# A change to a kernel

A Trainium2 kernel in raw Bass. Each change is traced through the code before it is run; then its result is given, and at the end why.

## The inputs

From the reference program:

~~~python
kernel_name = 'mk_xattn_ffn_d1_seqx_r4_db7af0'
~~~

The reference program's inputs, by name, type and shape:

~~~text
x: float32 [8, 256, 256]
ctx_1024: float32 [8, 77, 256]
itok_BxS_0_1023: int32 [8, 256]
itok_BxS2_0_2047: int32 [8, 77]
L0_xattn_q1_w: float32 [256, 256]
L0_xattn_q2_w: float32 [256, 256]
L0_xattn_kv1_w: float32 [512, 256]
L0_xattn_kv2_w: float32 [512, 256]
L0_xattn_proj_w: float32 [256, 256]
L0_xattn_proj_b: float32 [256]
L0_xattn_norm_w: float32 [256]
L0_xattn_lambda_1: float32 [1, 16, 1, 1]
L0_xattn_lambda_2: float32 [1, 16, 1, 1]
L0_ffn_gate_w: float32 [8, 256]
L0_ffn_gate_up_proj: float32 [8, 2048, 256]
L0_ffn_down_proj: float32 [8, 256, 1024]
~~~

## The kernel

This version passes the check below. Parts that the changes do not touch are left out, as marked.

~~~python
from contextlib import ExitStack
import numpy as np
import concourse.bass as bass
from concourse import mybir
F32 = mybir.dt.float32
BF16 = mybir.dt.bfloat16
F16 = mybir.dt.float16
I32 = mybir.dt.int32
U32 = mybir.dt.uint32
ALU = mybir.AluOpType
ACT = mybir.ActivationFunctionType
AX = mybir.AxisListType
P = 128
B, S, D = 8, 256, 256
SK = 77
H, HD = 16, 16
E, FF = 8, 1024
T = B * S
TT = T // P
TPB = S // P
KC = D // P
# ... lines 22 to 25 left out
NTP = NS * SUB
# ... lines 27 to 30 left out
BG = B // 2
KW = BG * SK
W1N, W2N = KC * 2 * FF, FC * D
EW = 2 * (W1N + W2N)
# ... lines 35 to 45 left out
JL = 4
# ... lines 47 to 49 left out
def moe_attention_kernel(nc, x, ctxT, wqT, wkT, wvT, projT, proj_b, norm_w, lam1, lam2, gateT, w1, w2, out):
    ctx = ExitStack()
    with ctx:
        def sb(name, shape, dt):
            return ctx.enter_context(nc.sbuf_tensor(name, shape, dt))
        def sem(name):
            return ctx.enter_context(nc.semaphore(name))
# ... lines 57 to 75 left out
        big = carver(late, 3 * EW)
        att = carver(FB[:, :], 3072)
        setup = carver(tail, EW)
        qst = [big(H * S, BF16).rearrange("p (h q) -> p h q", h=H) for _ in range(2)]
        kst = [big(H * 2 * SK, BF16).rearrange("p (h n) -> p h n", h=H) for _ in range(2)]
        VWP = H * VW + 16
        vp = big(B * VWP).rearrange("p (b n) -> p b n", b=B)
        wq_sb = big(KC * 2 * D).rearrange("p (k n) -> p k n", k=KC)
        bias_bc = big(D)
        gate_sb = big(KC * E).rearrange("p (k n) -> p k n", k=KC)
        bn = big(TPB * 2 * 6).rearrange("p (w t n) -> p w t n", w=2, t=TPB)
        mv = big(TPB * 2 * 2).rearrange("p (w t n) -> p w t n", w=2, t=TPB)
        veps = big(TPB * 3).rearrange("p (w t) -> p w t", w=3)
        rstd = big(TPB * 3).rearrange("p (w t) -> p w t", w=3)
        big(36)
        x2 = big(TPB * D).rearrange("p (t n) -> p t n", t=TPB)
        xmid = big(TPB * D).rearrange("p (t n) -> p t n", t=TPB)
        x2s = big(TPB * 2 * D, BF16).rearrange("p (t s n) -> p t s n", t=TPB, s=2)
        ql = big(4 * S, BF16).rearrange("p (m n) -> p m n", m=4)
        pj_sb = big(KC * D).rearrange("p (k n) -> p k n", k=KC)
        ots = big(4 * 512).rearrange("p (g n) -> p g n", g=4)
        xa = big(TPB * D).rearrange("p (t n) -> p t n", t=TPB)
        xd = big(TPB * D).rearrange("p (t n) -> p t n", t=TPB)
        mT = big(S, BF16)
        o_ab = big(TPB * 2 * D).rearrange("p (t a n) -> p t a n", t=TPB, a=2)
        o_sb = o_ab[:, :, 0, :]
        mx = big(TPB * 2 * H).rearrange("p (t a h) -> p t a h", t=TPB, a=2)
        mneg = big(TPB * 2 * 2 * H, BF16).rearrange("p (t a s h) -> p t a s h", t=TPB, s=2, a=2)
# ... lines 104 to 109 stand in the diff
        xnT = att(KC * S).rearrange("p (k n) -> p k n", k=KC)
        qh = att(4 * S, BF16).rearrange("p (m n) -> p m n", m=4)
        wk_sb = setup(KC * 2 * D).rearrange("p (k n) -> p k n", k=KC)
        wv_sb = setup(KC * D).rearrange("p (k n) -> p k n", k=KC)
        ctx_sb = setup(KC * B * SK).rearrange("p (k n) -> p k n", k=KC)
        kh = [setup(4 * KW, BF16).rearrange("p (m n) -> p m n", m=4) for _ in range(2)]
        kl = [setup(4 * KW, BF16).rearrange("p (m n) -> p m n", m=4) for _ in range(2)]
        after = carver(tail, 2 * W1N)
        oT, x2T, sq_junk = after(KC * P), after(KC * P), after(D)
# ... lines 119 to 158 left out
        r_past, r_here, r_left = (rt(NS * E).rearrange("p (i e) -> p i e", e=E) for _ in range(3))
        r_last = rt(E)
        r_exf, r_lenf = rt(NS), rt(NS)
        ffb = carver(FB[:, :], 13312)
        xg = [ffb(2 * D, BF16) for _ in range(2)]
        xgT = [ffb(4 * CAP, BF16).rearrange("p (c n) -> p c n", c=4) for _ in range(2)]
        hid = [ffb(CAP) for _ in range(2)]
        hT = [ffb(2 * CAP, BF16).rearrange("p (s n) -> p s n", s=2) for _ in range(3)]
        yT = ffb(KC * CAP).rearrange("p (k n) -> p k n", k=KC)
# ... lines 168 to 173 stand in the diff
        r_idx = te(FB[:, 7424:7424 + 2 * TT * E].bitcast(U32))
        banks = ctx.enter_context(nc.psum_tensor("bank", [P, 8, 512], F32))
        bank = [banks[:, i, :] for i in range(8)]
        sc_bank, st_bank, v_bank, ot_bank = bank[0:2], bank[2:4], bank[4:6], bank[4]
        k_bank = [bank[0:4], [*bank[4:6], *bank[2:4]]]
        A5, A6, A7 = bank[5], bank[6], bank[7]
        up_bank, turn_bank = [bank[0:2], bank[2:4]], bank[7]
        first_bank = bank[6], bank[7], bank[5], bank[0]
        def turned_bank(n):
            return turn_bank if n < 2 * NS - 1 else bank[0]
        def y_bank(s, kc):
            return bank[4 + (KC * s + kc) % 3]
        QROWS = 3 * HD + 2
        qd = [nc.dram_tensor(f"q_parts{p}", [2, QROWS, H, S], BF16, kind="Internal").ap() for p in range(2)]
        kd = [nc.dram_tensor(f"k_parts{n}", [2, 3 * HD, H, KW], BF16, kind="Internal").ap() for n in range(2)]
        xs = nc.dram_tensor("x_parts", [T + SUB * P, 2 * D], BF16, kind="Internal").ap()
# ... lines 190 to 233 left out
        o_ready = sem("o_ready")
# ... lines 235 to 237 left out
        otr_mm = sem("otr_mm")
        oT_ready = sem("oT_ready")
        pj_mm = sem("pj_mm")
        xd_in = sem("xd_in")
        xm1_ready = sem("xm1_ready")
        xm_ready = sem("xm_ready")
        ln2_stats = sem("ln2_stats")
        ln2_var = sem("ln2_var")
        ln2_rstd = sem("ln2_rstd")
# ... lines 247 to 252 stand in the diff
        top_ready = sem("top_ready")
        lg_ready = sem("lg_ready")
        w_hi = sem("w_hi")
        w_lo = sem("w_lo")
        route_d = sem("route_d")
        route_a = sem("route_a")
        route_m = sem("route_m")
        route_t = sem("route_t")
# ... lines 261 to 291 left out
        late_hi = sem("late_hi")
        neg_ready = sem("neg_ready")
        diff_mm = sem("diff_mm")
        diff_ready = sem("diff_ready")
        late_lo = sem("late_lo")
        y_out = [sem(f"y_out{p}") for p in range(2)]
        xg_in = [sem(f"xg_in{p}") for p in range(2)]
        xg_first = [sem(f"xg_first{p}") for p in range(2)]
        block = ctx.enter_context(nc.Block())
# ... lines 301 to 326 stand in the diff
        PE_END = (("X2", Z), ("DT", Z + 2), ("DT", Z + 3), ("X2", Z + 1), ("LG", Z), ("OT", Z + 2), ("PJ", Z + 2), ("OT", Z + 3), ("LG", Z + 1),
                  ("PJ", Z + 3), ("X2", Z + 2), ("X2", Z + 3), ("LG", Z + 2), ("LG", Z + 3))
        ACT_END = (("C2", Z), ("XH", Z), ("XH", Z + 1), ("SQ", Z + 2), ("OC", Z + 2), ("C2", Z + 1), ("SQ", Z + 3), ("OC", Z + 3), ("C2", Z + 2),
                   ("XH", Z + 2), ("C2", Z + 3), ("XH", Z + 3))
        DVE_END = (("N2", Z + 1), ("XL", Z), ("DV", Z + 2), ("DV", Z + 3), ("LC", Z), ("P1", Z + 2), ("P2", Z + 2), ("LC", Z + 1), ("P1", Z + 3),
                   ("P2", Z + 3), ("XL", Z + 1), ("N2", Z + 2), ("N2", Z + 3), ("XL", Z + 2), ("LC", Z + 2), ("XL", Z + 3), ("LC", Z + 3))
        END_BANK = {("X2", Z + 1): 0, ("LG", Z): 1, ("PJ", Z + 3): 0, ("LG", Z + 1): 4, ("OT", Z + 3): 6, ("X2", Z + 2): 5, ("LG", Z + 2): 2,
                    ("X2", Z + 3): 6, ("LG", Z + 3): 1}
        def bank_no(kind, n):
            return END_BANK.get((kind, n), {"OT": 5, "PJ": 7, "X2": 7, "LG": 5}[kind])
        def steps(plan, end=None):
            rest = []
            for b in range(B + 3):
                for kind, i, ahead in plan:
                    if FIRST.get(kind, 0) <= b + ahead < B:
                        if end is None or b < B:
# ... lines 343 to 355 left out
        def score_group(g):
            u, t = g // 2, g % 2
            return t, range(3 * u, min(3 * u + 3, H))
# ... lines 359 to 374 left out
        def x2T_of(n):
            return oT if n == TT - 1 else x2T
# ... lines 377 to 381 left out
        def _(sp):
            def load_x(b):
                if b > 1:
                    sp.wait_ge(xn_ready, 2 * b if b > 2 else 2)
                sp.dma_start(xd if b == 1 else xa, x[b * S:(b + 1) * S, :].rearrange("(t p) n -> p t n", p=P)).then_inc(x1_in if b == 1 else xa_in, 16)
# ... lines 387 to 405 left out
            def load_late(j):
                n, at = LATE[j]
                if j < LSTG:
                    sp.wait_ge(pv_mm, H * B)
# ... lines 410 to 416 left out
            def stack_out(dst, r, parts, a, done):
                rows = dst[a, r * HD:(r + 1) * HD].rearrange("d (j half) n -> j d (half n)", half=2)
                src = parts[:, 2 * a:2 * a + 2, :].rearrange("p m n -> p (m n)")
                sp.dma_start(rows, src).then_inc(done, 16)
# ... lines 421 to 430 left out
            def keys_in(b, half):
                heads = slice(half * H // 2, (half + 1) * H // 2)
                if b >= 2:
                    sp.wait_ge(st_mm, H * (b - 2) + (half + 1) * H // 2)
# ... lines 435 to 438 left out
            def queries_in(b, half):
                heads = slice(half * H // 2, (half + 1) * H // 2)
# ... lines 441 to 443 left out
            def shifts(b):
                sp.wait_ge(mT_ready, b + 1)
                for a in range(2):
                    sp.dma_start(qst[b % 2][64 * a + 48:64 * a + 50, :, :], mT[2 * H * a:2 * H * (a + 1), :]).then_inc(m_in, 16)
# ... lines 448 to 491 left out
            for i in range(SUB):
                sp.dma_start(xs[T + i * P:T + (i + 1) * P, :], o_sb[:, 0, :].bitcast(BF16)).then_inc(pads_out, 16)
                sp.dma_start(out[T + i * P:T + (i + 1) * P, :], o_sb[:, 0, :]).then_inc(pads_out, 16)
            sp.wait_ge(kd_out[1], 16 * 6)
            for kind, i, b in steps(SP_PLAN):
                r = b * S + i * P
                if kind == "QI":
                    keys_in(b, i)
                    queries_in(b, i)
                if kind == "QOH":
                    queries_out(b, i)
                if kind == "QOL":
                    queries_lo_out(b, i)
                if kind == "XA":
                    load_x(b)
                if kind == "SH":
                    shifts(b)
                if kind == "XD":
                    sp.wait_ge(*((xm1_ready, TPB * b) if b > 0 else (xn_ready, 2 * TPB)))
                    sp.dma_start(xd, x[b * S:(b + 1) * S, :].rearrange("(t p) n -> p t n", p=P)).then_inc(xd_in, 16)
                if kind == "OO":
                    sp.wait_ge(xm_ready, TPB * b + i + 1)
                    sp.dma_start(out[r:r + P, :], xmid[:, i, :]).then_inc(xm_out[i], 16)
                if kind == "XD" and b == B - 1:
                    for j in range(LSTG):
# ... lines 517 to 522 stand in the diff
            for n in range(EARLY * NCH, len(ATT)):
                park_piece(n)
            def turn_tile(s, i):
                c = SUB * s + i
                sp.wait_ge(xg_in[c % 2], 16 * (c // 2))
                if s >= 2:
                    sp.wait_ge(g_mm, FC * (s - 1))
                sp.dma_start(xgT[s % 2][:, :, i * P:(i + 1) * P], xg[c % 2].rearrange("p (k f) -> p k f", k=4), transpose=True).then_inc(xg_turned[c % 2], 16)
            def park_in():
# ... lines 532 to 547 left out
        def _(pool):
            pool_count = [0]
            def step(ins, n=pool_count):
                ins.then_inc(pool_step, 1)
                n[0] += 1
                pool.wait_ge(pool_step, n[0])
# ... lines 554 to 557 left out
            def lo_part(n, quarter):
# ... lines 559 to 561 left out
                nc.gpsimd.tensor_tensor(lo[:, c], stage[n % STG][:, c], hi[:, c], ALU.subtract).then_inc(w_lo, 1)
            def routing_constants():
                pool.wait_ge(v_ready, B)
# ... lines 565 to 570 left out
                nc.gpsimd.tensor_scalar(r_centred, r_iota, 1.0, -MIDDLE, ALU.mult, ALU.add).then_inc(rconst_ready, 1)
# ... lines 572 to 580 left out
            def add_epsilon(w, t, src, src_sem, k, mul, eps, done):
                pool.wait_ge(src_sem, k + 1)
                nc.gpsimd.tensor_scalar(veps[:, w, t:t + 1], src, mul, eps, ALU.mult, ALU.add).then_inc(done, 1)
            def inverse_root(w, t, src_sem, k, done):
                pool.wait_ge(src_sem, k + 1)
                nc.gpsimd.tensor_tensor(rstd[:, w, t:t + 1], veps[:, w, t:t + 1], negh[:, 0:1], ALU.pow).then_inc(done, 1)
# ... lines 587 to 593 left out
            for k in range(KC):
                pool.dma_start(pj_sb[:, k, :], projT[k * P:(k + 1) * P, :]).then_inc(smalls_in, 16)
                pool.dma_start(gate_sb[:, k, :], gateT[k * P:(k + 1) * P, :]).then_inc(smalls_in, 16)
# ... lines 597 to 611 left out
            for kind, i, b in steps(POOL_PLAN):
                if kind == "RS":
                    add_epsilon(0, i, mv[:, 0, i, 1:2], ln1_stats, TPB * b + i, 1.0, 1e-5, ln1_var)
                    inverse_root(0, i, ln1_var, TPB * b + i, ln1_rstd)
                if kind == "RM":
                    add_epsilon(2, i, sumsq[:, i:i + 1], ss_ready, TPB * b + i, 1.0 / D, 1e-6, rms_var)
# ... lines 618 to 623 left out
            for i in range(TPB):
                pool.wait_ge(xm_out[i], 16 * B)
                pool.wait_ge(x2_out[i], 16 * B)
            pool.wait_ge(route_a, 1)
            step(nc.gpsimd.tensor_scalar(r_sum, r_exp, 1.0, None, ALU.add))
# ... lines 629 to 631 left out
            nc.gpsimd.tensor_tensor(r_wl, r_w, r_wh, ALU.subtract).then_inc(parts_ready, 1)
# ... lines 633 to 641 left out
            def scatter(c):
# ... lines 643 to 646 left out
                pool.indirect_dma_start(out=out, out_offset=bass.IndirectOffsetOnAxis(ap=slot_tok[:, c:c + 1].bitcast(U32), axis=0),
                                        in_=result_tile(c), in_offset=None, compute_op=ALU.add).then_inc(y_out[c % 2], 16)
# ... lines 649 to 668 left out
        def _(act):
            def hi_part(n):
                act.wait_ge(stage_in[n % STG], 16 * (n // STG + 1))
                if n == EARLY * NCH:
                    act.wait_ge(v_ready, B)
# ... lines 674 to 685 left out
            def mt_copy(b):
# ... lines 687 to 689 left out
                nc.scalar.activation(mT[0:64, :], A6[0:64, 0:S // 2].bitcast(BF16), ACT.Copy).then_inc(mT_ready, 1)
            def exp(b, h):
                n = b * H + h
# ... lines 693 to 696 left out
            def ots_copy(b, g):
                act.wait_ge(pv_mm, H * b + 4 * g + 4)
# ... lines 699 to 701 left out
            def square(n, i):
                act.wait_ge(o_ready, n + 1)
                if n > 0:
                    act.wait_ge(ss_ready, n)
                nc.scalar.activation(sq_junk, o_sb[:, i, :], ACT.Square, accum_out=sumsq[:, i:i + 1]).then_inc(ss_ready, 1)
            def oT_copy(n):
                act.wait_ge(otr_mm, n + 1)
                if n > 0:
                    act.wait_ge(pj_mm, n)
                nc.scalar.activation(oT, bank[bank_no("OT", n)][:, 0:KC * P], ACT.Copy).then_inc(oT_ready, 1)
            def x2_hi(b, i):
# ... lines 713 to 721 stand in the diff
                    act.wait_ge(lg_mm, n)
                nc.scalar.activation(x2T_of(n), bank[bank_no("X2", n)][:, 0:KC * P], ACT.Copy).then_inc(x2T_ready, 1)
            def keys_hi(n, m):
                act.wait_ge(kv_mm, 4 * n + m + 1)
                nc.scalar.activation(kh[n][:, m, :], k_bank[n][m][:, 0:KW], ACT.Copy, scale=SCALE).then_inc(kh_ready, 1)
            def values(b):
                act.wait_ge(v_mm, b + 1)
                if b == 0:
                    act.wait_ge(vp_ready, 1)
                v = vp[0:SK, b, 0:H * VW].rearrange("p (h d) -> p h d", h=H)[:, :, 0:HD]
                nc.scalar.activation(v, v_bank[b % 2][0:SK, 0:D].rearrange("p (h d) -> p h d", h=H), ACT.Copy).then_inc(v_ready, 1)
# ... lines 733 to 753 left out
            for a in range(2):
                act.dma_start(qst[0][64 * a + 48:64 * a + 50, :, :], mT[2 * H * a:2 * H * (a + 1), :]).then_inc(m_in, 16)
# ... lines 756 to 763 left out
            def difference(j):
                act.wait_ge(diff_mm, j + 1)
                nc.scalar.activation(late_parts(j)[1], bank[(3, 4)[j % 2]][:, :], ACT.Copy).then_inc(diff_ready, 1)
            keys_written(act)
            for kind, i, b in steps(ACT_PLAN, ACT_END):
# ... lines 769 to 773 left out
                if kind == "OS":
                    ots_copy(b, i)
                if kind == "XC":
                    xnT_copy(b)
                if kind == "QH":
# ... lines 779 to 781 left out
                if kind == "SQ":
                    square(n, i)
                if kind == "OC":
                    oT_copy(n)
                if kind == "XH":
                    x2_hi(b, i)
                if kind == "C2":
                    x2T_copy(n)
                if kind == "H" and piece_of(b, i) is not None:
# ... lines 791 to 837 left out
        def _(dve):
            count = [0]
            def step(ins):
                count[0] += 1
                ins.then_inc(dve_step, 1)
                dve.wait_ge(dve_step, count[0])
# ... lines 844 to 852 left out
            def ln1_norm(b):
                for t in range(TPB):
# ... lines 855 to 857 left out
                    nc.vector.tensor_scalar(xn[:, t, :], x_of(b)[:, t, :], mv[:, 0, t, 0:1], rstd[:, 0, t:t + 1],
                                            ALU.subtract, ALU.mult).then_inc(xn_ready, 1)
            for n in range(3):
                nc.vector.memset(bank[n][:, (462, 462, 308)[n]:512], 0.0).then_inc(bank_ready, 1)
# ... lines 862 to 864 left out
            nc.vector.memset(o_sb[:, 0, :], 0.0).then_inc(zero_ready, 1)
            def keys_lo(n, m):
                dve.wait_ge(kh_ready, 4 * n + m + 1)
                nc.vector.scalar_tensor_tensor(out=kl[n][:, m, :], in0=k_bank[n][m][:, 0:KW], scalar=SCALE, in1=kh[n][:, m, :],
                                               op0=ALU.mult, op1=ALU.subtract).then_inc(kl_ready, 1)
# ... lines 870 to 875 left out
            nc.vector.memset(vp[:, :, 0:H * VW].rearrange("p b (h d) -> p b h d", h=H)[:, :, :, HD], 1.0).then_inc(vp_ready, 1)
            nc.vector.memset(vp[:, :, H * VW:VWP], 1.0).then_inc(vp_ready, 1)
            keys_lo(0, 3)
            ln1_stats_of(1)
            def q_lo(b, a):
                dve.wait_ge(qh_ready, 2 * b + a + 1)
                m = slice(2 * a, 2 * a + 2)
                nc.vector.tensor_tensor(ql[:, m, :].rearrange("p m n -> p (m n)"), (A6, A7)[a][:, :], qh[:, m, :].rearrange("p m n -> p (m n)"),
                                        ALU.subtract).then_inc(ql_ready, 1)
            def maxima(b, g):
# ... lines 886 to 888 left out
                nc.vector.tensor_reduce(mx[:, t, :, heads[0]:heads[0] + k].rearrange("p a h -> p h a"),
                                        sc_bank[g % 2][:, 0:2 * SK * k].rearrange("p (h a k) -> p h a k", a=2, k=SK), AX.X, ALU.max).then_inc(mx_ready, 1)
            def negate(b):
# ... lines 892 to 894 left out
                src = mx.rearrange("p t a h -> p (t a) h")
                hi, lo = (mneg.rearrange("p t a s h -> p (t a) s h")[:, :, k, :] for k in range(2))
                step(nc.vector.tensor_scalar(hi, src, -1.0, None, ALU.mult))
                nc.vector.scalar_tensor_tensor(out=lo, in0=src, scalar=-1.0, in1=hi,
                                               op0=ALU.mult, op1=ALU.subtract).then_inc(mneg_ready, 1)
# ... lines 900 to 903 left out
                keys_lo(1, m)
            ln1_stats_of(2)
            ln1_norm(2)
            q_lo(1, 0)
            q_lo(1, 1)
            for g in range(12):
                maxima(0, g)
            negate(0)
            ln1_stats_of(3)
# ... lines 913 to 918 stand in the diff
            q_lo(2, 0)
            for kind, i, b in steps(DVE_PLAN, DVE_END):
                n = TPB * b + i
                if kind == "LS":
                    ln1_stats_of(b)
                if kind == "LN":
                    ln1_norm(b)
                if kind == "QL":
                    q_lo(b, i)
                if kind == "MX":
                    maxima(b, i)
                if kind == "NEG":
                    negate(b)
                if kind == "DV":
# ... lines 933 to 936 left out
                    u = u.rearrange("p a (h d) -> p a h d", h=H)
                    step(nc.vector.reciprocal(rc, u[:, :, :, HD]))
                    step(nc.vector.tensor_tensor(rc[:, 1, :], rc[:, 1, :], lams[:, 2, :], ALU.mult))
                    if n - 1 > 0:
                        dve.wait_ge(pj_mm, n - 1)
                    step(nc.vector.tensor_tensor(o_ab[:, i].rearrange("p a (h d) -> p a h d", h=H), u[:, :, :, 0:HD],
                                                 rc.unsqueeze(3).broadcast_to([P, 2, H, HD]), ALU.mult))
                    nc.vector.tensor_tensor(o_sb[:, i, :], o_ab[:, i, 0, :], o_ab[:, i, 1, :], ALU.add).then_inc(o_ready, 1)
                if kind == "P1":
                    dve.wait_ge(pj_mm, n + 1)
# ... lines 947 to 950 left out
                    nc.vector.scalar_tensor_tensor(out=xmid[:, i, :], in0=bank[bank_no("PJ", n)][:, 0:D], scalar=rstd[:, 2, i:i + 1], in1=xd[:, i, :],
                                                   op0=ALU.mult, op1=ALU.add).then_inc(xm1_ready, 1)
                if kind == "P2":
                    dve.wait_ge(xm1_ready, n + 1)
                    nc.vector.tensor_tensor(xmid[:, i, :], xmid[:, i, :], bias_bc, ALU.add).then_inc(xm_ready, 1)
                    dve.wait_ge(xm_ready, n + 1)
                    step(nc.vector.bn_stats(bn[:, 1, i, :], xmid[:, i, :]))
                    nc.vector.bn_aggr(mv[:, 1, i, :], bn[:, 1, i, :]).then_inc(ln2_stats, 1)
# ... lines 959 to 965 stand in the diff
                if kind == "XL":
                    dve.wait_ge(x2h_ready, n + 1)
                    nc.vector.tensor_tensor(x2s[:, i, 1, :], x2[:, i, :], x2s[:, i, 0, :], ALU.subtract).then_inc(x2l_ready, 1)
                if kind == "LC":
                    if n == TT - 5:
                        keys_written(dve)
                        dve.wait_ge(v_ready, B)
                        nc.vector.tensor_scalar(nident, identf[:, :], -1.0, None, ALU.mult).then_inc(neg_ready, 1)
                        dve.wait_ge(rconst_ready, 8 + len(CANDS))
                        nc.vector.tensor_copy(r_cols, r_iota[:, 0:NTP].unsqueeze(2).broadcast_to([P, NTP, JL]))
                        nc.vector.tensor_copy(r_places, r_centred.unsqueeze(2).broadcast_to([P, P, JL]))
                        for c in range(2):
                            g = slice(c * TT // JL, (c + 1) * TT // JL)
# ... lines 979 to 984 stand in the diff
            def bc(v, n):
                return v.unsqueeze(2).broadcast_to([P, v.shape[1], n])
            dve.wait_ge(lg_ready, TT)
            dve.wait_ge(rconst_ready, 8 + len(CANDS))
            chosen = r_idx[:, :, 0:2].rearrange("p t c -> p c t").unsqueeze(3).broadcast_to([P, 2, TT, E])
            step(nc.vector.tensor_tensor(r_oh, r_rank.unsqueeze(1).unsqueeze(1).broadcast_to([P, 2, TT, E]), chosen, ALU.is_equal))
            nc.vector.tensor_tensor(r_mask, r_oh[:, 0], r_oh[:, 1], ALU.add).then_inc(route_m, 1)
            nc.vector.tensor_tensor(r_diff, r_max[:, :, 1], r_max[:, :, 0], ALU.subtract).then_inc(route_d, 1)
            dve.wait_ge(route_mm, 1)
            flat = lambda v: v.rearrange("p e t -> p (e t)")
            step(nc.vector.tensor_tensor_scan(flat(r_inc), flat(r_reset), bank[1][:, 0:P], 0.0, ALU.mult, ALU.add))
            step(nc.vector.tensor_tensor(flat(r_slot), flat(r_inc), bank[0][:, 0:P], ALU.add))
# ... lines 997 to 999 left out
            step(nc.vector.tensor_reduce(r_extra, r_over, AX.X, ALU.add))
            step(nc.vector.tensor_reduce(r_fits, r_extra, AX.X, ALU.add))
            step(nc.vector.tensor_scalar(r_fits, r_fits, float(NS - E), None, ALU.is_le))
            step(nc.vector.tensor_tensor(r_extra, r_extra, bc(r_fits, E), ALU.mult))
            step(nc.vector.tensor_reduce(r_nt, r_extra.rearrange("p j e -> p e j"), AX.X, ALU.max))
            step(nc.vector.tensor_scalar(r_nt, r_nt, 1.0, None, ALU.add))
            step(nc.vector.tensor_tensor_scan(r_end, r_one8, r_nt, 0.0, ALU.mult, ALU.add))
            step(nc.vector.reciprocal(r_inv, r_nt))
            step(nc.vector.tensor_tensor(r_inv, r_inc[:, :, TT - 1], r_inv, ALU.mult))
            step(nc.vector.tensor_scalar(r_sizei, r_inv, 1.0, float(CAP), ALU.add, ALU.min))
            step(nc.vector.tensor_copy(r_size, r_sizei))
            step(nc.vector.reciprocal(r_inv, r_size))
            step(nc.vector.tensor_tensor(r_start, r_end, r_nt, ALU.subtract))
            step(nc.vector.tensor_scalar(r_base, r_start, float(CAP), -MIDDLE, ALU.mult, ALU.add))
            step(nc.vector.tensor_scalar(r_gap, r_size, -1.0, float(CAP), ALU.mult, ALU.add))
            step(nc.vector.scalar_tensor_tensor(out=r_part, in0=r_slot, scalar=0.25, in1=bc(r_inv, TT), op0=ALU.add, op1=ALU.mult))
            step(nc.vector.tensor_scalar(r_parti, r_part, -0.5, None, ALU.add))
            step(nc.vector.tensor_tensor(r_part, r_parti, bc(r_gap, TT), ALU.mult))
            step(nc.vector.tensor_tensor(r_slot, r_slot, bc(r_base, TT), ALU.add))
            step(nc.vector.tensor_tensor(r_slot, r_slot, r_part, ALU.add))
            step(nc.vector.tensor_tensor(r_key, r_oh, r_slot.rearrange("p e t -> p t e").unsqueeze(1).broadcast_to([P, 2, TT, E]), ALU.mult))
            step(nc.vector.tensor_reduce(r_sl.rearrange("p (c t) -> p c t", c=2), r_key, AX.X, ALU.add))
            halves = lambda v: v.rearrange("p (g j) -> p g j", j=JL)
            step(nc.vector.tensor_scalar(r_tilei, r_sl, 1.0 / P, None, ALU.mult))
            step(nc.vector.tensor_copy(r_tile, halves(r_tilei)))
            step(nc.vector.scalar_tensor_tensor(out=r_pos, in0=r_tile, scalar=-float(P), in1=halves(r_sl), op0=ALU.mult, op1=ALU.add))
# ... lines 1026 to 1035 left out
            toks = bank[2][:, 0:NTP]
            step(nc.vector.scalar_tensor_tensor(out=r_free, in0=toks, scalar=0.0, in1=r_pad, op0=ALU.is_equal, op1=ALU.mult))
            nc.vector.scalar_tensor_tensor(out=slot_tok[:, :], in0=toks, scalar=-1.0, in1=r_free, op0=ALU.add, op1=ALU.add).then_inc(idx_ready, 1)
            dve.wait_ge(parts_ready, 1)
            for q in range(RG):
                g = slice(q * G, (q + 1) * G)
                for k, v in ((1, halves(r_wh)), (2, halves(r_wl))):
# ... lines 1043 to 1046 left out
            step(nc.vector.tensor_reduce(r_exf, r_past, AX.X, ALU.add))
            step(nc.vector.tensor_scalar(slot_at[:, 0:NS], r_exf[0:1, :], float(E - 1), float(EW), ALU.min, ALU.mult))
            step(nc.vector.tensor_tensor(r_here, slot_no, every(r_start), ALU.is_ge))
            step(nc.vector.tensor_tensor(r_here, r_here, r_past, ALU.subtract))
            step(nc.vector.tensor_tensor(r_last, r_start, r_size, ALU.mult))
            step(nc.vector.tensor_tensor(r_last, r_last, r_inc[:, :, TT - 1], ALU.add))
            step(nc.vector.tensor_tensor(r_left, slot_no, every(r_size), ALU.mult))
            step(nc.vector.tensor_tensor(r_left, every(r_last), r_left, ALU.subtract))
            step(nc.vector.tensor_tensor(r_left, r_left, every(r_size), ALU.min))
            step(nc.vector.tensor_tensor(r_left, r_left, r_here, ALU.mult))
            step(nc.vector.tensor_reduce(r_lenf, r_left, AX.X, ALU.add))
            nc.vector.tensor_scalar(slot_at[:, NS:2 * NS], r_lenf[0:1, :], 1.0, float(CAP), ALU.max, ALU.min).then_inc(slots_ready, 1)
            dve.wait_ge(route_mm, 3)
            step(nc.vector.tensor_copy(r_tab.rearrange("p k n -> p (k n)"), bank[1][:, 0:2 * NTP]))
            nc.vector.tensor_tensor(slot_w[:, :], r_tab[:, 0, :], r_tab[:, 1, :], ALU.add).then_inc(w_ready, 1)
# ... lines 1062 to 1068 left out
            def hidden_lo(k):
                dve.wait_ge(hi_ready, k + 1)
                nc.vector.tensor_tensor(hT[k % 3][:, 1, :], hid[k % 2], hT[k % 3][:, 0, :], ALU.subtract).then_inc(lo_ready, 1)
# ... lines 1072 to 1076 left out
            def result(c):
# ... lines 1078 to 1084 left out
                turned = turned_bank(c // 2)[:, c % 2 * D:(c % 2 + 1) * D]
                nc.vector.tensor_scalar(result_tile(c), turned, slot_w[:, c:c + 1], None, ALU.mult).then_inc(y_ready, 1)
            def late_lo_part(j):
                dve.wait_ge(late_hi, j + 1)
                hi, lo = late_parts(j)
                nc.vector.tensor_tensor(lo, late_stage[j % LSTG], hi, ALU.subtract).then_inc(late_lo, 1)
# ... lines 1091 to 1111 left out
        def _(pe):
            taken = {n: None for n in range(8)}
            def bank_for(n, sem_name, value):
                if taken[n]:
                    pe.wait_ge(*taken[n])
                taken[n] = (sem_name, value)
                return bank[n]
            pe.wait_ge(const_ready, 1)
            def transposed_x(b):
                pe.wait_ge(xn_ready, TPB * (b + 1))
                A = bank_for(6, xnT_ready, b + 1)
                for k in range(KC):
                    for t in range(TPB):
                        ins = nc.tensor.transpose(A[:, k * S + t * P:k * S + (t + 1) * P], xn[:, t, k * P:(k + 1) * P], identf[:, :])
                ins.then_inc(xt_mm, 1)
            def queries(b, a):
                pe.wait_ge(wq_in, 16 * KC)
                pe.wait_ge(xnT_ready, b + 1)
                A = bank_for(6 + a, ql_ready, 2 * b + a + 1)
                for half in range(2):
                    m = 2 * a + half
                    for k in range(KC):
                        ins = nc.tensor.matmul(A[:, half * S:(half + 1) * S], wq_sb[:, k, m * P:(m + 1) * P], xnT[:, k, :],
                                               start=(k == 0), stop=(k == KC - 1))
                ins.then_inc(q_mm, 1)
            def scores_for_max(b, g):
# ... lines 1138 to 1147 left out
                for n, h in enumerate(heads):
                    ins = nc.tensor.matmul(sc_bank[g % 2][:, 2 * SK * n:2 * SK * (n + 1)], qst[b % 2][:, h, t * P:(t + 1) * P], kst[b % 2][:, h, :],
                                           start=True, stop=True)
                ins.then_inc(sc_mm, 1)
            def transposed_max(b):
                pe.wait_ge(mneg_ready, b + 1)
                A = bank_for(6, mT_ready, b + 1)
                for t in range(TPB):
                    ins = nc.tensor.transpose(A[0:64, t * 64:(t + 1) * 64].bitcast(BF16), mneg[:, t].rearrange("p a s h -> p (a s h)"), ident[:, :])
                ins.then_inc(mt_mm, 1)
            def scores(b, h):
                n = H * b + h
# ... lines 1160 to 1164 left out
                for a in range(2):
                    ins = nc.tensor.matmul(st_bank[h % 2][0:SK, a * S:(a + 1) * S], kst[b % 2][:, h, a * SK:(a + 1) * SK], qst[b % 2][:, h, :],
                                           start=True, stop=True)
                ins.then_inc(st_mm, 1)
            def weighted_values(b, g):
                n = 4 * b + g
                if n == 0:
                    pe.wait_ge(v_ready, B)
# ... lines 1173 to 1176 left out
                for i in range(4):
                    h = 4 * g + i
                    nc.tensor.matmul(ot_bank[32 * i:32 * i + 32, :], vp[0:SK, b, h * VW:h * VW + 32], pr[(4 * n + i) % 8][0:SK, :],
                                     start=True, stop=True).then_inc(pv_mm, 1)
            def heads_to_tokens(n, i):
                pe.wait_ge(ots_ready, 4 * (n // TPB) + 4)
                for a in range(2):
                    A = bank_for((2 if n == TT - 1 else 5) + a, o_ready, n + 1)
                    for g in range(4):
# ... lines 1186 to 1199 stand in the diff
                ins.then_inc(done, 1)
            transposed_x(0)
            pe.wait_ge(bank_ready, 3)
            pe.wait_ge(kvw_in, 16 * KC)
            pe.wait_ge(ctx_in, 16 * KC)
            def keys(n):
                for m in range(4):
                    if n == 1 and m >= 2:
                        pe.wait_ge(kl_ready, m + 1)
                    for k in range(KC):
                        ins = nc.tensor.matmul(k_bank[n][m][:, 0:KW], wk_sb[:, k, m * P:(m + 1) * P], ctx_sb[:, k, n * KW:(n + 1) * KW],
                                               start=(k == 0), stop=(k == KC - 1))
                    ins.then_inc(kv_mm, 1)
            def values(b):
# ... lines 1214 to 1219 left out
                for k in range(KC):
                    ins = nc.tensor.matmul(v_bank[b % 2][0:SK, 0:D], ctx_sb[:, k, b * SK:(b + 1) * SK], wv_sb[:, k, :],
                                           start=(k == 0), stop=(k == KC - 1))
                ins.then_inc(v_mm, 1)
# ... lines 1224 to 1255 left out
            def differences(n):
                for j in range(unit[0], unit[0] + n):
                    if j == 0:
                        pe.wait_ge(neg_ready, 1)
                        pe.wait_ge(o_ready, TT)
                        pe.wait_ge(lg_ready, TT - 2)
                        pe.wait_ge(ots_ready, 4 * B)
# ... lines 1263 to 1265 left out
                    to = bank[(3, 4)[j % 2]][:, :]
# ... lines 1267 to 1269 left out
            for kind, i, b in steps(PE_PLAN, PE_END):
                n = TPB * b + i
                if (kind, n) == PE_END[0]:
                    taken.update({0: (mx_ready, 12 * B), 1: (mx_ready, 12 * B), 2: (p_ready, H * B), 3: (p_ready, H * B), 4: (ots_ready, 4 * B)})
                if kind == "S":
                    scores(b, i)
                if kind == "PV":
                    weighted_values(b, i)
                if kind == "XT":
                    transposed_x(b)
                if kind == "Q":
                    queries(b, i)
                if kind == "SC":
                    scores_for_max(b, i)
                if kind == "MT":
                    transposed_max(b)
# ... lines 1286 to 1298 stand in the diff
                _, v = nc.values_load_multi_w_load_instructions(slot_at[0:1, :], engines=[pe.engine], min_val=0, max_val=(E - 1) * EW,
                                                                skip_runtime_bounds_check_because=clamped)
                return v[0:NS], [nc.s_assert_within(n, 1, CAP, skip_runtime_bounds_check_because=clamped) for n in v[NS:2 * NS]]
            def set_length(s):
                pe.move_shape([long[s % 2]], [[(1, length[s])]])
            differences(UNITS[0])
            pe.wait_ge(route_m, 1)
            mask = r_mask.rearrange("p t e -> p e t")
            nc.tensor.matmul(bank[0][:, 0:P], r_before, mask, start=True, stop=True)
            nc.tensor.matmul(bank[1][:, 0:P], r_ones, mask, start=True, stop=True).then_inc(route_mm, 1)
            differences(UNITS[1])
            for j in range(2 * TT):
# ... lines 1311 to 1315 left out
                ins = nc.tensor.matmul(bank[2][:, 0:NTP], oneh[:, g, :, o], rtab[:, g, 0, :, o], start=(j == 0), stop=(j == 2 * TT - 1))
            ins.then_inc(route_mm, 1)
            differences(UNITS[3])
            for j in range(2 * TT):
# ... lines 1320 to 1322 left out
                ins = nc.tensor.matmul(bank[1][:, 0:2 * NTP], oneh[:, g, :, o], rtab[:, g, 1:3, :, o].rearrange("p k n -> p (k n)"),
                                       start=(j == 0), stop=(j == 2 * TT - 1))
            ins.then_inc(route_mm, 1)
            wf = WE[:, :, :].rearrange("p e n -> p (e n)")
            def turned_rows(i):
                pe.wait_ge((xg_in if i < 2 else xg_first)[i % 2], 16)
                A = first_bank[i][:, 0:2 * P].bitcast(BF16)
                for c in range(4):
                    ins = nc.tensor.transpose(A[:, c * P:(c + 1) * P], gathered(i)[:, c * P:(c + 1) * P], ident[:, :])
                ins.then_inc(xgt_mm, 1)
            def up(s, c, at):
# ... lines 1334 to 1348 left out
                for gu in range(2):
                    to = up_bank[k % 2][gu][:, :].shape_from_register(long[s % 2])
                    for z, (kc, wpart, part) in enumerate(terms):
                        o = wpart * W1N + kc * 2 * FF + gu * FF + c * P
                        ins = nc.tensor.matmul(to, wf[:, bass.ds(at + o, P)], xgT[s % 2][:, 2 * part + kc, :].shape_from_register(long[s % 2]),
                                               start=(z == 0), stop=(z == len(terms) - 1))
                ins.then_inc(g_mm, 1)
            def down(s, c, at):
# ... lines 1357 to 1360 left out
                for kc in range(KC):
# ... lines 1362 to 1365 left out
                    for wpart, part in ((0, 0), (0, 1), (1, 0)):
                        o = 2 * W1N + wpart * W2N + c * D + kc * P
                        first = c == 0 and wpart == 0 and part == 0
                        last = c == FC - 1 and wpart == 1
                        ins = nc.tensor.matmul(to, wf[:, bass.ds(at + o, P)], hT[k % 3][:, part, :].shape_from_register(long[s % 2]),
                                               start=first, stop=last, skip_group_check=True)
                ins.then_inc(d_mm, 1)
            def turned_result(s, half):
# ... lines 1374 to 1377 left out
                for i in range(2):
                    r = (2 * half + i) * P
                    for kc in range(KC):
                        ins = nc.tensor.transpose(turned_bank(2 * s + half)[:, i * D + kc * P:i * D + (kc + 1) * P], yT[:, kc, r:r + P], identf[:, :])
                ins.then_inc(yt_mm, 1)
# ... lines 1383 to 1410 left out
_SHAPES = {"x": (T, D), "ctxT": (D, B * SK), "wqT": (D, 2 * D), "wkT": (D, 2 * D), "wvT": (D, D), "projT": (D, D),
           "proj_b": (D,), "norm_w": (D, 1), "lam1": (H,), "lam2": (H,), "gateT": (D, E), "w1": (E, P, W1N), "w2": (E, P, W2N)}
def kernel(**inputs):
# ... lines 1414 to 1418 left out
    def by_half(w1, w2):
        return np.stack([w1, w2]).reshape(2, H // 2, 2, HD, D).transpose(4, 0, 2, 1, 3).reshape(D, 2 * D)
    arrays = {
        "x": a["x"].reshape(T, D),
        "ctxT": a["ctx_1024"].reshape(B * SK, D).T,
        "wqT": by_half(a["L0_xattn_q1_w"], a["L0_xattn_q2_w"]),
        "wkT": by_half(kv1[:D], kv2[:D]),
        "wvT": kv1[D:].T,
        "projT": a["L0_xattn_proj_w"].T,
        "proj_b": a["L0_xattn_proj_b"],
        "norm_w": a["L0_xattn_norm_w"].reshape(D, 1),
        "lam1": a["L0_xattn_lambda_1"].reshape(H),
        "lam2": a["L0_xattn_lambda_2"].reshape(H),
        "gateT": a["L0_ffn_gate_w"].T,
        "w1": a["L0_ffn_gate_up_proj"].transpose(0, 2, 1).reshape(E, KC, P, 2 * FF).transpose(0, 2, 1, 3).reshape(E, P, W1N),
        "w2": a["L0_ffn_down_proj"].transpose(0, 2, 1).reshape(E, FC, P, D).transpose(0, 2, 1, 3).reshape(E, P, W2N),
# ... lines 1435 to 1437 left out
    out = nc.dram_tensor("out", (T + SUB * P, D), F32, kind="ExternalOutput").ap()
    moe_attention_kernel(nc, *args, out)
    r = _run(nc, [{k: cont(v) for k, v in arrays.items()}], core_ids=[0])
    return r.results[0]["out"][:T].reshape(B, S, D)
~~~

## The check

Each version is built for the chip and then run in the instruction-level simulator with its race detector on. The run must end, and the outputs must be finite and agree with the reference within bounds. A version can fail by a data race, a semaphore race, a deadlock, NaN or inf, wrong values, a read of memory that it has not written, or a refusal by the build. The simulator fills memory that was never written with NaN and refuses most reads of bytes that still belong to an earlier tile. The race detector takes semaphore waits and drains, with what follows from them, as order. Queue order serves between TensorE's matmuls and transposes, except in the row-tile case below; on another engine it does not order a compute instruction's write after an earlier compute instruction's read, whatever the distance. It also counts as data races, when nothing orders them, two engines on one PSUM bank and 32-partition quadrant, reads included; two matmuls from different row tiles of one tiling mode into one bank and quadrant; and two Pool instructions in which different Q7 cores both read or both write the same 16 partitions, the cores being counted from each operand's start partition. A wait on an engine's compute instruction covers its earlier compute instructions. Most reads of SBUF or PSUM bytes last written under another tensor's name are refused, padding included.

## Change 1, to the kernel above

~~~diff
--- before.py
+++ after.py
@@ -104,6 +104,8 @@
         sumsq = big(TPB)
         rc = big(2 * H).rearrange("p (a h) -> p a h", a=2)
         lams = big(3 * H).rearrange("p (a h) -> p a h", a=3)
+        gates = big(KC * 2 * E, BF16).rearrange("p (k s e) -> p k s e", k=KC, s=2)
+        sums = big(TPB * E).rearrange("p (t e) -> p t e", t=TPB)
         normw = big(KC)
         negh = big(2)
         xn = att(TPB * D).rearrange("p (t n) -> p t n", t=TPB)
@@ -168,6 +170,7 @@
         y_sb = [ffb(D) for _ in range(2)]
         spare = carver(FB[:, 7680:13312], 5632)
         pr = [tail[:, 2 * W1N + 1024 * n:2 * W1N + 1024 * (n + 1)].bitcast(F32) for n in range(4)] + [spare(512) for _ in range(4)]
+        x2T_parts = [v.rearrange("p (c n) -> p c n", c=2 * KC) for v in (x2T.bitcast(BF16), spare(2 * KC * P, BF16))]
         late_stage = [tail[:, 2 * W1N + CH * n:2 * W1N + CH * (n + 1)].bitcast(F32) for n in range(LSTG)]
         stage = [FB[:, 3072 + 2 * CH * n:3072 + 2 * CH * (n + 1)].bitcast(F32) for n in range(STG)]
         r_max = te(FB[:, 7168:7168 + 2 * TT * E].bitcast(F32))
@@ -247,6 +250,8 @@
         x2_ready = sem("x2_ready")
         x2h_ready = sem("x2h_ready")
         x2l_ready = sem("x2l_ready")
+        gates_ready = sem("gates_ready")
+        x2_turned = [sem(f"x2_turned{t}") for t in range(TPB)]
         x2t_mm = sem("x2t_mm")
         x2T_ready = sem("x2T_ready")
         lg_mm = sem("lg_mm")
@@ -301,26 +306,26 @@
         PE_PLAN = (
             ("DT", 0, -1), ("S", 2, 0), ("SC", 2, 1), ("S", 3, 0), ("X2", 0, -2), ("SC", 3, 1), ("S", 4, 0), ("S", 5, 0), ("PV", 0, 0),
             ("OT", 0, -1), ("S", 6, 0), ("S", 7, 0), ("SC", 4, 1), ("SC", 5, 1), ("DT", 1, -1), ("PJ", 0, -1), ("SC", 6, 1), ("S", 8, 0),
-            ("S", 9, 0), ("SC", 7, 1), ("PV", 1, 0), ("XT", 0, 3), ("LG", 0, -2), ("SC", 8, 1), ("SC", 9, 1), ("X2", 1, -2), ("S", 10, 0),
-            ("S", 11, 0), ("SC", 10, 1), ("Q", 0, 3), ("SC", 11, 1), ("OT", 1, -1), ("S", 12, 0), ("PV", 2, 0), ("S", 13, 0), ("PJ", 1, -1),
+            ("S", 9, 0), ("SC", 7, 1), ("PV", 1, 0), ("XT", 0, 3), ("SC", 8, 1), ("SC", 9, 1), ("X2", 1, -2), ("S", 10, 0),
+            ("S", 11, 0), ("SC", 10, 1), ("Q", 0, 3), ("SC", 11, 1), ("LG", 0, -2), ("OT", 1, -1), ("S", 12, 0), ("PV", 2, 0), ("S", 13, 0), ("PJ", 1, -1),
             ("MT", 0, 1), ("S", 14, 0), ("S", 15, 0), ("LG", 1, -2), ("Q", 1, 3), ("PV", 3, 0), ("SC", 0, 2), ("S", 0, 1), ("S", 1, 1), ("SC", 1, 2))
         ACT_PLAN = (
-            ("E", 1, 0), ("E", 2, 0), ("E", 3, 0), ("C2", 0, -2), ("XH", 0, -2), ("E", 4, 0), ("E", 5, 0), ("OC", 0, -1), ("E", 6, 0), ("E", 7, 0),
-            ("SQ", 0, -1), ("OS", 0, 0), ("H", 2, 0), ("E", 8, 0), ("E", 9, 0), ("OS", 1, 0), ("XC", 0, 3), ("H", 0, 1), ("XH", 1, -2), ("E", 10, 0),
+            ("E", 1, 0), ("E", 2, 0), ("E", 3, 0), ("C2", 0, -2), ("XH", 0, -2), ("E", 4, 0), ("XH", 1, -2), ("E", 5, 0), ("OC", 0, -1), ("E", 6, 0), ("E", 7, 0),
+            ("SQ", 0, -1), ("OS", 0, 0), ("H", 2, 0), ("E", 8, 0), ("E", 9, 0), ("OS", 1, 0), ("XC", 0, 3), ("H", 0, 1), ("E", 10, 0),
             ("E", 11, 0), ("SQ", 1, -1), ("C2", 1, -2), ("QH", 0, 3), ("OC", 1, -1), ("E", 12, 0), ("E", 13, 0), ("OS", 2, 0), ("MC", 0, 1),
             ("E", 14, 0), ("E", 15, 0), ("H", 1, 1), ("QH", 1, 3), ("OS", 3, 0), ("E", 0, 1))
         DVE_PLAN = (
-            ("QL", 1, 2), ("MX", 0, 1), ("MX", 1, 1), ("DV", 0, -1), ("MX", 2, 1), ("MX", 3, 1), ("N2", 1, -2), ("LN", 0, 3), ("MX", 4, 1),
-            ("MX", 5, 1), ("DV", 1, -1), ("MX", 6, 1), ("MX", 7, 1), ("P1", 0, -1), ("LC", 0, -2), ("MX", 8, 1), ("MX", 9, 1), ("MX", 10, 1),
-            ("P2", 0, -1), ("MX", 11, 1), ("NEG", 0, 1), ("QL", 0, 3), ("XL", 0, -2), ("XL", 1, -2), ("P1", 1, -1), ("N2", 0, -1), ("P2", 1, -1),
+            ("QL", 1, 2), ("MX", 0, 1), ("MX", 1, 1), ("N2", 1, -2), ("DV", 0, -1), ("MX", 2, 1), ("MX", 3, 1), ("XL", 0, -2), ("LN", 0, 3), ("MX", 4, 1),
+            ("XL", 1, -2), ("MX", 5, 1), ("DV", 1, -1), ("MX", 6, 1), ("MX", 7, 1), ("P1", 0, -1), ("MX", 8, 1), ("MX", 9, 1), ("MX", 10, 1),
+            ("P2", 0, -1), ("MX", 11, 1), ("NEG", 0, 1), ("QL", 0, 3), ("LC", 0, -2), ("P1", 1, -1), ("N2", 0, -1), ("P2", 1, -1),
             ("LC", 1, -2), ("LS", 0, 4))
         POOL_PLAN = (
             ("L", 9, -1), ("L", 10, -1), ("L", 11, -1), ("L", 0, 0), ("RM", 1, -2), ("L", 1, 0), ("L", 2, 0), ("R2", 0, -2), ("R2", 1, -2),
             ("L", 3, 0), ("RS", 0, 3), ("L", 4, 0), ("L", 5, 0), ("L", 6, 0), ("L", 7, 0), ("RS", 1, 3), ("RM", 0, -1), ("L", 8, 0))
         SP_PLAN = (
-            ("QI", 1, 1), ("OX", 0, -3), ("OX", 1, -3), ("W", 2, 0), ("QOH", 0, 2), ("OO", 0, -2), ("XD", 0, -1), ("QOL", 0, 2), ("W", 0, 1),
-            ("OO", 1, -2), ("QOH", 1, 2), ("QOL", 1, 2), ("XA", 0, 4), ("W", 1, 1), ("QI", 0, 2), ("SH", 0, 1))
-        FIRST = {"XT": 3, "XC": 3, "Q": 3, "QH": 3, "QL": 2, "QOH": 2, "QOL": 2, "QI": 2, "LS": 4, "RS": 4, "LN": 4, "XA": 4, "SC": 1,
+            ("QI", 1, 1), ("W", 2, 0), ("QOH", 0, 2), ("OO", 0, -2), ("XD", 0, -1), ("QOL", 0, 2), ("W", 0, 1),
+            ("OX", 0, -2), ("OX", 1, -2), ("QOH", 1, 2), ("QOL", 1, 2), ("OO", 1, -2), ("XA", 0, 4), ("W", 1, 1), ("QI", 0, 2), ("SH", 0, 1))
+        FIRST = {"X2": B - 2, "C2": B - 2, "XT": 3, "XC": 3, "Q": 3, "QH": 3, "QL": 2, "QOH": 2, "QOL": 2, "QI": 2, "LS": 4, "RS": 4, "LN": 4, "XA": 4, "SC": 1,
                  "MX": 1, "W": 0}
         SPLIT_FIRST = 2
         Z = TT - 4
@@ -517,6 +522,10 @@
                         load_late(j)
                 if kind == "OX":
                     sp.wait_ge(x2l_ready, TPB * b + i + 1)
+                    if TPB * b + i < Z:
+                        if b > 0:
+                            sp.wait_ge(lg_mm, TPB * (b - 1) + i + 1)
+                        sp.dma_start(x2T_parts[i], x2s[:, i].rearrange("p s (k f) -> p (s k) f", k=KC), transpose=True).then_inc(x2_turned[i], 16)
                     sp.dma_start(xs[r:r + P, :], x2s[:, i].rearrange("p s n -> p (s n)")).then_inc(x2_out[i], 16)
                 if kind == "W" and piece_of(b, i) is not None and piece_of(b, i) >= SPLIT_FIRST + STG:
                     load_piece(piece_of(b, i))
@@ -713,9 +722,10 @@
                 act.wait_ge(x2_ready, TPB * b + i + 1)
                 if b > 0:
                     act.wait_ge(x2_out[i], 16 * b)
+                    act.wait_ge(x2_turned[i], 16 * min(b, Z // TPB))
                 nc.scalar.activation(x2s[:, i, 0, :], x2[:, i, :], ACT.Copy).then_inc(x2h_ready, 1)
             def x2T_copy(n):
-                act.wait_ge(x2t_mm, n + 1)
+                act.wait_ge(x2t_mm, n - Z + 1)
                 if n == TT - 1:
                     act.wait_ge(pj_mm, TT)
                 elif n > 0:
@@ -913,6 +923,8 @@
             dve.wait_ge(smalls_in, 16 * 9)
             for k in range(KC):
                 nc.vector.tensor_scalar(pj_sb[:, k, :], pj_sb[:, k, :], normw[:, k:k + 1], None, ALU.mult).then_inc(pj_ready, 1)
+            step(nc.vector.tensor_copy(gates[:, :, 0, :], gate_sb))
+            nc.vector.tensor_tensor(gates[:, :, 1, :], gate_sb, gates[:, :, 0, :], ALU.subtract).then_inc(gates_ready, 1)
             step(nc.vector.tensor_tensor(lams[:, 2, :], lams[:, 1, :], lams[:, 0, :], ALU.subtract))
             step(nc.vector.tensor_scalar(lams[:, 2, :], lams[:, 2, :], -0.1, None, ALU.add))
             ln1_norm(3)
@@ -959,7 +971,8 @@
                 if kind == "N2":
                     dve.wait_ge(ln2_rstd, n + 1)
                     if b > 0:
-                        dve.wait_ge(x2t_mm, TPB * (b - 1) + i + 1)
+                        if n - TPB >= Z:
+                            dve.wait_ge(x2t_mm, n - TPB - Z + 1)
                         dve.wait_ge(x2l_ready, TPB * (b - 1) + i + 1)
                     nc.vector.tensor_scalar(x2[:, i, :], xmid[:, i, :], mv[:, 1, i, 0:1], rstd[:, 1, i:i + 1],
                                             ALU.subtract, ALU.mult).then_inc(x2_ready, 1)
@@ -979,6 +992,10 @@
                             nc.vector.tensor_copy(r_toks[:, g, :], r_tok.rearrange("p (g j) -> p g j", j=JL))
                     dve.wait_ge(lg_mm, n + 1)
                     token_logits = bank[bank_no("LG", n)][:, 0:E]
+                    if n < Z:
+                        halves = bank[bank_no("LG", n)][:, 0:2 * E].rearrange("p (s e) -> p e s", s=2)
+                        token_logits = sums[:, i, :]
+                        step(nc.vector.tensor_reduce(token_logits, halves, AX.X, ALU.add))
                     nc.vector.max(out=r_max[:, n, :], in_=token_logits).then_inc(top_ready, 1)
                     dve.wait_ge(top_ready, n + 1)
                     nc.vector.max_index(out=r_idx[:, n, :], in_max=r_max[:, n, :], in_values=token_logits).then_inc(lg_ready, 1)
@@ -1186,14 +1203,23 @@
                         c = a * S + i * P
                         ins = nc.tensor.transpose(A[:, g * P:(g + 1) * P], ots[:, g, c:c + P], identf[:, :])
                 ins.then_inc(dt_mm, 1)
-            def turned(src, src_sem, n, done, bank_no, taken_by):
+            def gate_products(n, i):
+                if n == 0:
+                    pe.wait_ge(gates_ready, 1)
+                pe.wait_ge(x2_turned[i], 16 * (n // TPB + 1))
+                A = bank_for(bank_no("LG", n), lg_ready, n + 1)
+                for c in range(2 * KC):
+                    ins = nc.tensor.matmul(A[:, 0:2 * E], x2T_parts[i][:, c, :], gates[:, c % KC].rearrange("p s e -> p (s e)"),
+                                           start=(c == 0), stop=(c == 2 * KC - 1))
+                ins.then_inc(lg_mm, 1)
+            def turned(src, src_sem, n, done, bank_no, taken_by, count):
                 pe.wait_ge(src_sem, n + 1)
-                A = bank_for(bank_no, taken_by, n + 1)
+                A = bank_for(bank_no, taken_by, count)
                 for k in range(KC):
                     ins = nc.tensor.transpose(A[:, k * P:(k + 1) * P], src[:, k * P:(k + 1) * P], identf[:, :])
                 ins.then_inc(done, 1)
-            def product(src, src_sem, n, weights, width, done, bank_no, taken_by):
-                pe.wait_ge(src_sem, n + 1)
+            def product(src, src_sem, count, n, weights, width, done, bank_no, taken_by):
+                pe.wait_ge(src_sem, count)
                 A = bank_for(bank_no, taken_by, n + 1)
                 for k in range(KC):
                     ins = nc.tensor.matmul(A[:, 0:width], src[:, k * P:(k + 1) * P], weights[:, k, :], start=(k == 0), stop=(k == KC - 1))
@@ -1286,13 +1312,15 @@
                 if kind == "DT":
                     heads_to_tokens(n, i)
                 if kind == "OT":
-                    turned(o_sb[:, i, :], o_ready, n, otr_mm, bank_no(kind, n), oT_ready)
+                    turned(o_sb[:, i, :], o_ready, n, otr_mm, bank_no(kind, n), oT_ready, n + 1)
                 if kind == "PJ":
-                    product(oT, oT_ready, n, pj_sb, D, pj_mm, bank_no(kind, n), xm1_ready)
+                    product(oT, oT_ready, n + 1, n, pj_sb, D, pj_mm, bank_no(kind, n), xm1_ready)
                 if kind == "X2":
-                    turned(x2[:, i, :], x2_ready, n, x2t_mm, bank_no(kind, n), x2T_ready)
-                if kind == "LG":
-                    product(x2T_of(n), x2T_ready, n, gate_sb, E, lg_mm, bank_no(kind, n), lg_ready)
+                    turned(x2[:, i, :], x2_ready, n, x2t_mm, bank_no(kind, n), x2T_ready, n - Z + 1)
+                if kind == "LG" and n < Z:
+                    gate_products(n, i)
+                if kind == "LG" and n >= Z:
+                    product(x2T_of(n), x2T_ready, n - Z + 1, n, gate_sb, E, lg_mm, bank_no(kind, n), lg_ready)
             long = [nc.tensor.shape_register(n) for n in range(2)]
             clamped = "the vector engine bounds the table by min and max before it stores it"
             def slot_table():
~~~

### Trace

1. Hunks in order.
 - `gates` (32 BF16) and `sums` (16 F32) are carved from `big`.
 - `x2T_parts`: tile 0 aliases `x2T`, tile 1 takes 512 BF16 of `spare`.
 - New semaphores: `gates_ready`, `x2_turned[0..1]`.
 - Plans: PE moves `LG 0`; ACT moves `XH 1`; DVE moves `N2 1`, `XL 0`, `XL 1`, `LC 0`; SP moves `OX` from -3 to -2 and puts `OO 1` after both `OX`. `FIRST` limits `X2`, `C2` to b >= 6.
 - SP `OX`: a DMA transpose into `x2T_parts[i]` for n < Z.
 - ACT: `x2_hi` waits on `x2_turned`; `x2T_copy` counts from Z.
 - DVE: writes `gates`; `N2` waits on `x2t_mm` only from Z on; `LC` reduces 16 columns into `sums`.
 - PE: `gate_products`, new count arguments, dispatch by n < Z.

2. Space in `big`, in 2-byte columns, limit 3*EW = 36864 (W1N 4096, W2N 2048, EW 12288). With VW = 17: qst 8192, kst 4928, vp 4608, wq 2048 give 19776. Bias to `big(36)` brings 20480. x2, xmid, x2s, ql, pj bring 25600. ots, xa, xd bring 31744. mT, o_ab bring 34048. The small ones bring 34468, the new ones 34532, the last two 34540. It fits. `spare` uses 4*1024 + 512 = 4608 of 5632.

3. The transpose. The source `x2s[:, i]` viewed `p (s k) f` is [128, 4, 128] BF16 and the destination is [128, 4, 128]; `turn_tile` has the same form. The Trainium skill's DMA page asks for HWDGE, an SBUF destination, 2-byte elements and 32-byte alignment. SP is HWDGE; x2s starts at column 22528 of its carver, a multiple of 32 bytes there. Both printed transposes issue from SP, so there is one stream among the printed lines. Chunk c = s*KC + k matches `gates[:, c % KC]`.

4. Reuse of `x2T_parts[i]`. Could transpose b overwrite chunks still being read? `sp.wait_ge(lg_mm, TPB * (b - 1) + i + 1)` waits for the previous product of that i. Its reader waited for `x2_turned[i]` at 16*(n//2+1), so only one DMA per semaphore is in flight. At b = 0 tile 0 lies over `wk_sb`, whose reads are behind `kv_mm`, `kh_ready` and DVE's later `x2l_ready`. At n = 12 `x2T_copy` waits for `lg_mm` 12, which covers the last product. Closed.

5. `x2s` hi rewritten by `x2_hi(b)`: it waits for `x2_out[i]` 16*b and `x2_turned[i]` 16*min(b, 6); transposes exist for b = 0..5. The lo half is written after `x2h_ready`. Closed. `x2` rewritten by `N2`: `x2l_ready` covers both the ACT and DVE reads; for n = 14, 15 PE also reads it, and `x2t_mm` 1, 2 is awaited. Closed.

6. Counts from Z = 12. TT = 16, so `X2` and `C2` run only for n = 12..15, from the END lists, giving x2t_mm and x2T_ready 1..4. `turned(..., n - Z + 1)` and `product(..., n - Z + 1, ...)` agree.

7. `gates`: written after `smalls_in` 144, with a `step` between copy and subtraction; PE waits for `gates_ready` at n = 0. The BF16 products give hi and lo of both operands, summed in FP32 and reduced over s. `sums[:, i]` is rewritten two tiles later, after `step` waits in `DV` that cover the earlier `max_index`. The local name `halves` is reassigned to the lambda before the routing code uses it. Closed.

8. Does a middle trip, b = 4, complete? `LG 0` (n = 4) needs `OX 0` of tile group 2, which needs `XL 0`; this follows `MX 3`, and `XH 0` follows `E 3`. `XH 1` needs `N2 1`, now ahead of `DV 0`, and that needs only Pool's R2. `OT 1` needs bank 5 freed by `LC 0`, which follows `QL 0`; Q 0 precedes LG 0 on PE. `OO 1` of group 2 waits behind `OX 1`, whose `XL 1` comes before `P1 1` in `DVE_PLAN`. The trip closes.

9. The last trips run in a different order. Does the new SP order suit `DVE_END`? SP runs `steps(SP_PLAN)` without an END list, so at b = 8 it has `OO(0, 6)`, `XD(0, 7)`, then `OX(0, 6)`, `OX(1, 6)`, and only afterwards `OO(1, 6)`.
 - `OX(0, 6)`: `sp.wait_ge(x2l_ready, TPB * b + i + 1)` = 13, met by `("XL", Z)`, second in `DVE_END`.
 - `OX(1, 6)`: needs 14. The loop gives 12 (groups 0..5), `XL Z` the 13th, `XL Z+1` the 14th.
 - In `DVE_END`, `("XL", Z + 1)` stands after `("P1", Z + 3), ("P2", Z + 3)`.

10. What does `P1` of n = 15 need? It writes `xmid[:, 1, :]`, which held tile 13, group 6. The DMA that reads that tile is `OO(1, 6)`: `sp.dma_start(out[r:r + P, :], xmid[:, i, :]).then_inc(xm_out[i], 16)`. Lines 947 to 950, between P1's `pj_mm` wait and its write, are left out. However, the only printed signal that this DMA has read `xmid` is `xm_out[i]`, and no other printed wait before that write covers it; Pool's printed wait is only at the end. The passing kernel must order this overwrite after the DMA, so `P1` at b = 7 must wait, directly or not, for `xm_out[1]` at 16*7 = 112, the seven stores of groups 0..6.

11. Following that: DVE at `P1(Z+3)` waits for the seventh store on `xm_out[1]`. SP has not issued `OO(1, 6)`, because it stands at `OX(1, 6)` waiting for `x2l_ready` 14. That increment comes from `XL(Z+1)`, behind `P1(Z+3)` in DVE's in-order stream. The cycle is DVE P1(15) -> SP OO(tile 13) -> SP OX(tile 13) -> DVE XL(13) -> DVE P1(15).

12. Why was the earlier order safe? At b = 8 the old SP plan ran `OX` for group 5, already complete, then `OO(1, 6)`; `OX` for group 6 came at b = 9. Moving `OX` to -2 and `OO 1` behind it makes the cycle, while `DVE_END` was not touched. Could lines 343 to 355 reorder SP? With `end=None` the printed call gives nothing to splice, and plan order within b is the natural reading.

13. Weighing: buffers, counts and numerics close. The tail cycle depends on no timing; if the hidden P1 wait were absent, the same place would be a race on `xmid`, which the passing version rules out. The forecast is a deadlock near the end of attention, with SP at `OX(1, 6)` and DVE at `P1(Z+3)`.

Verdict before the run: it deadlocks (chance of passing: 6 in 100).

### Result

The version deadlocked.

~~~text
DeadlockException: Deadlock detected!
simulate(): machine quiescent with 12 timeline(s) still parked — deadlock:
  Core 0: DVE waits for SP, SP waits for DVE.
  Core 0: DVE is stuck at I-4343 (TensorScalarPtr, kernel.py:963): xm_out1 (Sem208) is 96 and must be >= 112. SP I-482 (DMACopy, kernel.py:519) would add 16, but comes 1 instruction after I-480, where SP is stuck; 1 more instruction would add to it.
  Core 0: SP is stuck at I-480 (DMACopy, kernel.py:529): x2l_ready (Sem159) is 13 and must be >= 14. DVE I-4351 (TensorTensor, kernel.py:981) would add 1, but comes 4 instructions after I-4343, where DVE is stuck; 2 more instructions would add to it.
  Core 0: ACT is stuck at I-2530 (EventSemaphore, just before kernel.py:733): x2t_mm (Sem163) is 2 and must be >= 3. PE I-6843 (Matmult, kernel.py:1219) would add 1, but comes 2 instructions after I-6841, where PE is stuck; 1 more ins
~~~

## Trying a fix

Step 11 found this cycle: DVE's `xm_out1` at 96 of 112 is the missing seventh `OO 1` store, and SP's `x2l_ready` at 13 of 14 is the missing `XL(Z+1)`. `SP_PLAN` must issue `OO 1` before `OX 1`; ACT and PE only follow.

~~~diff
--- before.py
+++ after.py
@@ -325,5 +325,5 @@
         SP_PLAN = (
             ("QI", 1, 1), ("W", 2, 0), ("QOH", 0, 2), ("OO", 0, -2), ("XD", 0, -1), ("QOL", 0, 2), ("W", 0, 1),
-            ("OX", 0, -2), ("OX", 1, -2), ("QOH", 1, 2), ("QOL", 1, 2), ("OO", 1, -2), ("XA", 0, 4), ("W", 1, 1), ("QI", 0, 2), ("SH", 0, 1))
+            ("OO", 1, -2), ("OX", 0, -2), ("OX", 1, -2), ("QOH", 1, 2), ("QOL", 1, 2), ("XA", 0, 4), ("W", 1, 1), ("QI", 0, 2), ("SH", 0, 1))
         FIRST = {"X2": B - 2, "C2": B - 2, "XT": 3, "XC": 3, "Q": 3, "QH": 3, "QL": 2, "QOH": 2, "QOL": 2, "QI": 2, "LS": 4, "RS": 4, "LN": 4, "XA": 4, "SC": 1,
                  "MX": 1, "W": 0}
~~~

`OO 1` of group b - 2 needs only `xm_ready` from DVE's previous trip, so SP issues it without waiting on the current `XL`. At b = 8 the seventh store then frees `P1(Z+3)`, `XL(Z+1)` follows, and `OX(1, 6)` gets its 14. No count or buffer moves. What remains is a race or a wrong expert choice that the deadlock hid, in the left-out carvers or in the split gate products; that is the smaller weight. Chance of passing: 80 in 100.

The patched version passed the check.

The run confirms the cycle and its cure, though not on a chip: the patched version passes, with `OO 1` queued ahead of both `OX` entries. The transposes and the two-trip distance stay. "`SP_PLAN` must issue `OO 1` before `OX 1`" is too strong: moving `("XL", Z + 1)` ahead of `("P1", Z + 3)` in `DVE_END` would break the same cycle. No run tried that place.

## Why change 1 failed

The deciding rule comes from the code and the message: each stream runs in order, and each waits for an increment queued behind the other's wait. Before the change, `OX` ran a trip later, so each store from `xmid` went out ahead of the same tile's `OX`. A chip would hang too: the debugging page of the Trainium skill lists an unsatisfiable set of semaphore waits as a cause of hangs.

The trace in hindsight. The forecast was right, by the real cause; steps 9 to 11 decided it, and their counts hold.

Step 8 is false where it says of `N2 1` "that needs only Pool's R2": for b > 0 `N2` also waits for `x2l_ready`, which at tile 5 must reach 2*1+1+1 = 4. Tile 3's `XL` supplies it a trip earlier on DVE, so the trip still closes.

Step 10 rested on the left-out lines 947 to 950; the message confirms that wait. Step 12's doubt about lines 343 to 355 reordering SP is settled by I-482 standing behind I-480. Step 2 took VW = 17 from a left-out line. The patched version passed, so the check shows no second fault behind the deadlock.

To carry over. When a store is moved behind another wait in one engine's plan, replay the tail trips against the other engines' separate END lists. Check that no increment awaited ahead of the store is queued behind an overwrite that waits for that same store.
